# A change to a kernel

A Trainium2 kernel in raw Bass. Each change is traced through the code before it is run; then its result is given, and at the end why.

## The inputs

From the reference program:

~~~python
kernel_name = 'mk_conv_preact_d2_conv_nchw32_r4_d6d470'
~~~

The reference program's inputs, by name, type and shape:

~~~text
x: float32 [8, 32, 64, 64]
L0_conv_W_ih_f: float32 [64, 32]
L0_conv_W_hh_f: float32 [64, 16]
L0_conv_b_ih_f: float32 [64]
L0_conv_b_hh_f: float32 [64]
L0_conv_W_ih_b: float32 [64, 32]
L0_conv_W_hh_b: float32 [64, 16]
L0_conv_b_ih_b: float32 [64]
L0_conv_b_hh_b: float32 [64]
L0_conv_W_lin: float32 [32, 32]
L0_conv_b_lin: float32 [32]
L1_conv_conv_w: float32 [32, 32, 3, 3]
L1_conv_conv_b: float32 [32]
L1_conv_offx_dw_w: float32 [32, 1, 3, 3]
L1_conv_offx_dw_b: float32 [32]
L1_conv_offx_bn_g: float32 [32]
L1_conv_offx_bn_b: float32 [32]
L1_conv_offx_pw_w: float32 [9, 32, 1, 1]
L1_conv_offx_pw_b: float32 [9]
L1_conv_offy_dw_w: float32 [32, 1, 3, 3]
L1_conv_offy_dw_b: float32 [32]
L1_conv_offy_bn_g: float32 [32]
L1_conv_offy_bn_b: float32 [32]
L1_conv_offy_pw_w: float32 [9, 32, 1, 1]
L1_conv_offy_pw_b: float32 [9]
L1_conv_dscx_w: float32 [32, 32, 9]
L1_conv_dscy_w: float32 [32, 32, 9]
L1_conv_fus_w: float32 [32, 96, 1, 1]
L1_conv_fus_bn_g: float32 [32]
L1_conv_fus_bn_b: float32 [32]
~~~

## The kernel

This version passes the check below. Parts that the changes do not touch are left out, as marked.

~~~python
import concourse.bass as bass
from concourse import mybir
from contextlib import ExitStack
F32 = mybir.dt.float32
BF16 = mybir.dt.bfloat16
P = 128
Q = 4
C = 32
S = 64
PIX = S * S
L = 2 * PIX
HID = 16
K = 9
SEQ = 2 * S
DQ = Q * HID
GROUP = 4
NG = S // GROUP
ROWS = 8
CH = ROWS * S
NCH = L // CH
PAD = S + 2
PARTS = 3
ONE_ROW = 3 * C + PARTS * K
NROW = ONE_ROW + 2
HROWS = ROWS // 2
SL = HROWS * S
NSEL = Q * 4 + 2
GN_EPS = 1e-5
BN_EPS = 1e-5
GN1, GN2, BN, BNF = range(4)
(V_BLIN, V_CONVB, V_FG, V_FB, V_G1, V_G2) = range(6)
V_DWB, V_BNG, V_BNB, V_PWB = 6, 8, 10, 12
NVEC = 14
def build(nc, x, wx, whh, wlin, gate_bias, gate_ind, cw, fus, dsc, dwd, pw, dm, vec, avg, sel, pos, out):
    ACT = mybir.ActivationFunctionType
    ALU = mybir.AluOpType
    AX = mybir.AxisListType
    ds = bass.ds
    ctx = ExitStack()
    with ctx:
        def sb(name, shape, dt=F32):
            return ctx.enter_context(nc.sbuf_tensor(name, shape, dt))
        def sem(name):
            return ctx.enter_context(nc.semaphore(name))
# ... lines 45 to 61 left out
        psum = ctx.enter_context(nc.psum_tensor("psum", [P, 8 * CH], F32))
        ps = [psum[:, i * CH:(i + 1) * CH] for i in range(8)]
        xv = xs[:, :].rearrange("p (b f t) -> p b f t", b=2, f=S)
        xg = img[:, 0:L].rearrange("p (b f t) -> p b f t", b=2, f=S)
        pad = img[:, :].rearrange("p (b h w) -> p b h w", b=2, h=PAD)
        acc = seq[:, 0:L]
        hall = seq[:, 0:L].rearrange("p (f b t) -> p f b t", f=S, b=2)
        accv = acc.rearrange("p (b h w) -> p b h w", b=2, h=S)
        o = 0
        def region(n):
            nonlocal o
            o += n
            return wide[:, o - n:o]
        wx_s = region(2 * 4 * DQ).rearrange("p (d g m) -> p d g m", d=2, g=4)
        whh_s = region(4 * P).rearrange("p (g m) -> p g m", g=4)
        wlin_s = region(P)
        gb_f = region(2 * P)[0:12, :].rearrange("p (a m) -> p a m", a=2)
        gb_r = region(P)[0:12, :]
        gb_1 = region(P // 2)[0:12, :].bitcast(BF16)
        gb_2 = region(P // 2)[0:12, :].bitcast(BF16)
        gb_f32 = region(P // 2)
        gb_b = gb_f32.bitcast(BF16)
        gi_f32 = region(2 * GROUP * S)
        gi_b = gi_f32.bitcast(BF16)
        cells = region(2 * 5 * S).rearrange("p (b g n) -> p b g n", b=2, g=5)
        prod = region(2 * 2 * S).rearrange("p (b n) -> p b n", b=2)
        tc_ = region(2 * S).rearrange("p (b n) -> p b n", b=2)
        hst = region(2 * GROUP * SEQ).rearrange("p (s n) -> p s n", s=2 * GROUP)
        xst = region(2 * 2 * GROUP * SEQ).rearrange("p (s d f n) -> p s d f n", s=2, d=2, f=GROUP)
        dsc_s = region(2 * K * P)[0:C, :].rearrange("p (a k m) -> p a k m", a=2, k=K)
        f23_s = region(3 * C)[0:C, :].rearrange("p (a m) -> p a m", a=3)
        assert o <= 2 * L
        h_x = wide[:, 0:L]
        h_y = wide[:, L:2 * L]
        hxv = h_x.rearrange("p (b h w) -> p b h w", b=2, h=S)
        hyt = h_y.rearrange("p (b w h) -> p b w h", b=2, w=S)
        def hy_chunk(n, rows=slice(0, P)):
            r0 = n % (NCH // 2) * ROWS
            return hyt[rows, n // (NCH // 2), :, r0:r0 + ROWS]
        o = 0
        wcv = wc[:, :, :].rearrange("p a (k o) -> p a k o", k=K)
        xc = region(2 * SL).rearrange("p (a n) -> p a n", a=2)
        vt = region(2 * 4 * Q * SL).rearrange("p (a k q n) -> p a k q n", a=2, k=4, q=Q)
        v8 = region(2 * 2 * SL).rearrange("p (a q n) -> p a q n", a=2, q=2)
        yt = region(2 * Q * HROWS * P).rearrange("p (a q r m) -> p a q r m", a=2, q=Q, r=HROWS)
        oc = region(SL).bitcast(BF16).rearrange("p (a n) -> p a n", a=2)
        assert o <= 2 * L
        fin = h_y
# ... lines 110 to 117 left out
        ob = [offs[:, a * L:(a + 1) * L] for a in range(2)]
        x_in = [sem(f"x_in{n}") for n in range(4)]; lstm_in = sem("lstm_in"); conv_in = sem("conv_in"); misc_in = sem("misc_in")
        pos_in = sem("pos_in"); dmask_in = sem("dmask_in"); act_turn = sem("act_turn"); stored = sem("stored"); stored_pool = sem("stored_pool")
        mean_in = sem("mean_in"); mean_out = sem("mean_out"); dev_in = sem("dev_in")
        var_out = sem("var_out"); sqrt_in = sem("sqrt_in"); sqrt_out = sem("sqrt_out")
        norm_done = sem("norm_done"); link = sem("link")
        xg_ready = sem("xg_ready"); x1_act = sem("x1_act"); gb_ready = sem("gb_ready"); gb_zero = sem("gb_zero"); halved = sem("halved")
        gates_ready = [sem(f"gates_ready{b}") for b in range(2)]
        sig_ready = [sem(f"sig_ready{b}") for b in range(2)]
        prod_ready = [sem(f"prod_ready{b}") for b in range(2)]
        c_ready = [sem(f"c_ready{b}") for b in range(2)]
        tc_ready = [sem(f"tc_ready{b}") for b in range(2)]
        h_ready = [sem(f"h_ready{b}") for b in range(2)]
        xst_ready = sem("xst_ready"); x_used = sem("x_used")
        hf_stored = sem("hf_stored"); h_stored = sem("h_stored"); h_last = sem("h_last")
        pool_turn = sem("pool_turn")
        lin_ready = sem("lin_ready"); x1_ready = sem("x1_ready")
        fuse_mm = sem("fuse_mm"); zeroed = sem("zeroed"); fuse_ev = sem("fuse_ev"); pool_chain = sem("pool_chain")
        pad_zero = sem("pad_zero"); pad_ready = [sem(f"pad_ready{b}") for b in range(2)]
        conv_mm = sem("conv_mm"); conv_ev = sem("conv_ev"); hx_mm = sem("hx_mm"); hx_ev = sem("hx_ev")
        hy_mm = sem("hy_mm"); hy_ev = sem("hy_ev")
        relu_x = sem("relu_x"); relu_y = sem("relu_y")
        off_mm, part1, rest1, part2, rest2, part3 = ([sem(f"{n}{a}") for a in "xy"]
                                                     for n in ("off_mm", "part1", "rest1", "part2", "rest2", "part3"))
        y8_zero = sem("y8_zero"); y8_half = sem("y8_half"); y8_read = sem("y8_read"); v8_ready = sem("v8_ready")
        xc_ready = sem("xc_ready"); oc_ready = sem("oc_ready"); d_ready = sem("d_ready"); d_read = sem("d_read"); v_ready = sem("v_ready")
        y_ready = sem("y_ready"); y_read = sem("y_read"); y8_ready = sem("y8_ready")
        out_ready = sem("out_ready"); out_read = sem("out_read"); fin_relu = sem("fin_relu"); fin_ready = sem("fin_ready")
        def pad_rows(b, row, dy, dx, n):
            return pad[:, b, ds(row + dy, n), dx:dx + S]
        def stream_gates(b, j):
            c0 = (4 * (j // GROUP) + 2 * b) * CH
            return psum[:, c0:c0 + 2 * CH].rearrange("p (g f t) -> p g f t", g=4, f=GROUP)[:, :, j % GROUP]
        UNROLL = 2 * GROUP
        HATS = 9
        def hat_tile(par, i):
            return v8[:, par, :, :] if i == 8 else vt[:, par, i // 2, 2 * (i % 2):2 * (i % 2) + 2, :]
        USES, Y8_USE = 10, 0
        def use_bank(par, u):
            return ps[(0, 2, 1)[u % 3] if par == 0 else (2, 0, 1)[u % 3]]
        def use_free(par, u):
            return (-2, 0, -1)[u] if u < 3 else u - 2
        def hat_use(i):
            return i if i < Y8_USE else i + 1
        Y_BANK, O_BANK = (3, 4, 5, 6), 7
        PAIRS = 5
        NORM_BANK = 7
        PLACES = {0: 0, 2: 1, 1: 2}
        TURN = (0, 2, 1)
# ... lines 167 to 173 left out
        X_PLACE = {n: i for jobs in CONV_ROUNDS for i, (j, n) in enumerate(jobs) if j == 1}
        def conv_bank(m, i):
            return ps[4 * (m % 2) + i]
        ROUNDS = 4
        RC = NCH // ROUNDS
        FUSED_AT = K * C
        BY_ACT = tuple(range(1, NCH, 3))
        def by_act(n):
            return sum(1 for m in BY_ACT if m <= n)
        def by_dve(n):
            return n + 1 - by_act(n)
        block = ctx.enter_context(nc.Block())
        def load_x(queue, n, qs):
            b, rows = n // 2, slice((n % 2) * S // 2, (n % 2 + 1) * S // 2)
            for q in qs:
                queue.dma_start(xv[C * q:C * q + C, b, rows], x[2 * q + b, :, rows, :]).then_inc(x_in[n], 16)
        def store_out(queue, c, qs, landed):
            b, h0 = c // 4, 16 * (c % 4)
            for q in qs:
                queue.dma_start(out[2 * q + b, :, h0:h0 + 16, :],
                                fin.rearrange("p (b h w) -> p b h w", b=2, h=S)[C * q:C * q + C, b, h0:h0 + 16]
                                ).then_inc(landed, 16)
        @block.sync
        def _(sp):
            for n in range(4):
                load_x(sp, n, (0, 1))
            sp.dma_start(wx_s, wx).then_inc(lstm_in, 16)
            sp.dma_start(whh_s, whh).then_inc(lstm_in, 16)
            sp.dma_start(wlin_s, wlin).then_inc(lstm_in, 16)
            sp.wait_ge(lin_ready, NCH)
            sp.dma_start(dmask, dm.bitcast(BF16)).then_inc(dmask_in, 16)
            sp.wait_ge(conv_ev, NCH)
            sp.wait_ge(norm_done, BN + 1)
            for a in range(2):
                sp.dma_start(ob[a][ONE_ROW + 1:ONE_ROW + 2, :], pos.bitcast(BF16)).then_inc(pos_in, 16)
            for c in range(8):
                sp.wait_ge(fin_ready, c + 1)
                store_out(sp, c, (0, 1), stored)
            sp.wait_ge(stored, 16 * 8 * 2)
        @block.gpsimd
        def _(pool):
            chain = [0]
            def step(ins):
                chain[0] += 1
                ins.then_inc(pool_chain, 1)
                pool.wait_ge(pool_chain, chain[0])
            nc.gpsimd.memset(gi_f32, 0.0)
            nc.gpsimd.memset(gb_f32, 0.0).then_inc(gb_zero, 1)
            nc.gpsimd.memset(y8[:, :, :, :, :], 0.0).then_inc(y8_zero, 1)
            nc.gpsimd.memset(cells, 0.0)
            nc.gpsimd.memset(hst, 0.0).then_inc(zeroed, 1)
            nc.gpsimd.nop().then_inc(h_stored, 2)
            def stage_x(rows, rows_b, par):
                nc.gpsimd.tensor_copy(xst[:, par, 0].rearrange("p f (b t) -> p f b t", b=2),
                                      xg[:, :, rows, :].rearrange("p b f t -> p f b t"))
                nc.gpsimd.tensor_copy(xst[:, par, 1, ::-1].rearrange("p f (b t) -> p f b t", b=2),
                                      xg[:, :, rows_b, :].rearrange("p b f t -> p f b t")).then_inc(xst_ready, 1)
            def store_h(rows, rows_b, par, count, stores, staged):
                for b in range(2):
                    pool.wait_ge(h_ready[b], count)
                pool.wait_ge(xst_ready, staged)
                pool.sem_inc(pool_turn, 1)
                tile = hst[:, par * GROUP:(par + 1) * GROUP]
                nc.gpsimd.tensor_copy(hall[0:DQ, rows].rearrange("p f b t -> p f (b t)"), tile[0:DQ]).then_inc(hf_stored, 1)
                pool.wait_ge(hf_stored, stores)
                pool.sem_inc(pool_turn, 1)
                nc.gpsimd.tensor_copy(hall[DQ:P, rows_b].rearrange("p f b t -> p f (b t)"), tile[DQ:P, ::-1]
                                      ).then_inc(h_stored, 1)
            def halve(w, by):
                return nc.gpsimd.tensor_scalar(w, w, by, 1.0, ALU.mult, ALU.mult)
            pool.wait_ge(lstm_in, 16 * 5)
            pool.sem_inc(pool_turn, 1)
            halve(wx_s[:, :, 1:4, :], 0.5)
            halve(whh_s[:, 0, :], 0.5)
            halve(whh_s[:, 1:4, :], 0.25)
            halve(wlin_s, 0.5).then_inc(halved, 1)
            pool.wait_ge(xst_ready, 1)
            stage_x(ds(GROUP, GROUP), ds(S - 2 * GROUP, GROUP), 1)
            with pool.Fori(0, NG // 2 - 1) as it:
                for par in range(2):
                    pool.wait_ge(x_used, it * 2 + (par + 1))
                    pool.wait_ge(h_stored, it * 2 + (par + 2))
                    pool.sem_inc(pool_turn, 1)
                    stage_x(ds(it * (2 * GROUP) + (par + 2) * GROUP, GROUP),
                            ds(it * (-2 * GROUP) + (S - (par + 3) * GROUP), GROUP), par)
                    store_h(ds(it * (2 * GROUP) + par * GROUP, GROUP),
                            ds(it * (-2 * GROUP) + (S - (par + 1) * GROUP), GROUP), par,
                            it * (2 * GROUP) + ((par + 1) * GROUP + 1), it * 2 + (par + 1), it * 2 + (par + 3))
            store_h(ds(S - 2 * GROUP, GROUP), ds(GROUP, GROUP), 0, S - GROUP + 1, NG - 1, NG)
            pool.wait_ge(h_stored, 2 + NG - 1)
            pool.wait_ge(x_used, NG)
            nc.gpsimd.memset(pad[:, :, 0:PAD:PAD - 1, :], 0.0).then_inc(pad_zero, 1)
            nc.gpsimd.memset(pad[:, :, 1:1 + S, 0:PAD:PAD - 1], 0.0).then_inc(pad_zero, 1)
            for a in range(2):
                pool.wait_ge(off_mm[a], 2 * ROUNDS)
            def last_hat(par):
                nc.gpsimd.tensor_scalar(v8[:, par], v8[:, par], 1.0, 1.0, ALU.min, ALU.subtract).then_inc(v8_ready, 1)
            def chunk(a, b, r, g, fresh):
                for par in range(2):
                    if not fresh:
                        pool.wait_ge(d_ready, r * (2 * HATS) + (2 * HATS * g + HATS * par - HATS))
                    r4 = ds(r * ROWS + (1 + HROWS * par), HROWS)
                    src = pad[:, b, r4, 1:1 + S] if a == 0 else pad[:, b, 1:1 + S, r4].rearrange("p h w -> p w h")
                    nc.gpsimd.tensor_copy(oc[0:NROW, par, :], offs[0:NROW, ds(r * CH + (a * L + b * PIX + par * SL), SL)]
                                          ).then_inc(oc_ready, 1)
                    if not fresh:
                        pool.wait_ge(d_read, r * (2 * USES) + (2 * USES * g + USES * par - USES))
                    nc.gpsimd.tensor_copy(xc[:, par, :].rearrange("p (r n) -> p r n", r=HROWS), src).then_inc(xc_ready, 1)
                    if not fresh:
                        last_hat(par)
            pool.wait_ge(pos_in, 32)
            for a in range(2):
                pool.wait_ge(part3[a], 2 * ROUNDS)
            for a in range(2):
                for b in range(2):
# ... lines 289 to 291 left out
                    if g0 == NCH:
                        pool.wait_ge(y_ready, Q * 2 * NCH)
                        step(nc.gpsimd.tensor_copy(wc[:, 0, :], wc[:, 1, :]))
                    with pool.Fori(1 if g0 == 0 else 0, 8) as r:
                        chunk(a, b, r, g0, False)
            for par in range(2):
                pool.wait_ge(d_read, 2 * 2 * NCH * USES + USES * par - USES)
                last_hat(par)
            for c in range(8):
                pool.wait_ge(fin_ready, c + 1)
                store_out(pool, c, (2, 3), stored_pool)
            pool.wait_ge(stored_pool, 16 * 8 * 2)
        @block.scalar
        def _(act):
# ... lines 306 to 312 left out
            def norm_sqrt(i, n):
                act.wait_ge(sqrt_in, i + 1)
                nc.scalar.activation(nt[:, 3, 0:n], nt[:, 2, 0:n], ACT.Sqrt).then_inc(sqrt_out, 1)
            norm_sqrt(GN1, 2)
            act.wait_ge(norm_done, GN1 + 1)
            nc.scalar.activation(xg[:, 1], xv[:, 1], ACT.Identity, bias=coef[:, GN1, 1, 1:2],
                                 scale=coef[:, GN1, 0, 1:2]).then_inc(xg_ready, 1)
            act.dma_start(dsc_s, dsc).then_inc(conv_in, 16)
            act.dma_start(f23_s[:, 0:3, :], fus[1]).then_inc(conv_in, 16)
# ... lines 322 to 325 left out
            act.dma_start(sels[:, :, :], sel.bitcast(BF16)).then_inc(conv_in, 16)
            def gate_functions(b, j, count):
                act.wait_ge(gates_ready[b], count)
                nc.scalar.activation(cells[:, b, 0:4, :], stream_gates(b, j), ACT.Tanh).then_inc(sig_ready[b], 1)
            def cell_tanh(b, count):
                act.wait_ge(c_ready[b], count)
                nc.scalar.activation(tc_[:, b], cells[:, b, 4, :], ACT.Tanh, scale=0.5).then_inc(tc_ready[b], 1)
            def act_step(j, count):
                for b in range(2):
                    gate_functions(b, j, count)
                    cell_tanh(b, count)
# ... lines 337 to 362 left out
                    def evacuate(own, at):
                        src = conv_bank(m, i)[at, :]
                        if j == 2:
                            to, src = hy_chunk(n, own), src.rearrange("p (h w) -> p w h", h=ROWS)
                        else:
                            to = acc[own, n * CH:(n + 1) * CH]
                        return nc.scalar.activation(to, src, ACT.Identity, bias=bias[at, 0:1])
# ... lines 370 to 378 left out
            def relu_y_round(rd):
                v = h_y[:, rd * RC * CH:(rd + 1) * RC * CH]
                nc.scalar.activation(v, v, ACT.Relu, bias=coef[:, BN, 1, 1:2], scale=coef[:, BN, 0, 1:2]
                                     ).then_inc(relu_y, 1)
            def parts_x(rd):
                for ready, done in ((off_mm[0], part1[0]), (rest1[0], part2[0]), (rest2[0], part3[0])):
                    for n in range(2):
                        act.wait_ge(ready, 2 * rd + n + 1)
                        nc.scalar.activation(ob[0][0:ONE_ROW + 1, (RC * rd + 2 * n) * CH:(RC * rd + 2 * n + 2) * CH],
                                             psum[0:ONE_ROW + 1, 2 * n * CH:(2 * n + 2) * CH], ACT.Identity,
                                             bias=vecs[0:ONE_ROW + 1, V_PWB:V_PWB + 1]).then_inc(done, 1)
                    if done is part1[0] and rd + 1 < ROUNDS:
                        relu_y_round(rd + 1)
# ... lines 392 to 412 left out
        def _(dve):
            chain = [0]
            def step(ins):
                chain[0] += 1
                ins.then_inc(link, 1)
                dve.wait_ge(link, chain[0])
            def norm(i, n, eps, gamma, beta):
# ... lines 420 to 430 left out
                dve.wait_ge(var_out, i + 1)
                v.tensor_scalar(t[2], gv, float(eps), None, ALU.add).then_inc(sqrt_in, 1)
                dve.wait_ge(sqrt_out, i + 1)
                step(v.reciprocal(t[4], t[3]))
# ... lines 435 to 437 left out
                step(v.tensor_tensor(sc, t[4], t[5], ALU.mult))
                if gamma is not None:
                    step(v.tensor_tensor(sc, sc, gamma, ALU.mult))
                step(v.tensor_tensor(t[7], t[6], sc, ALU.mult))
                if beta is None:
                    ins = v.tensor_scalar(sh, t[7], -1.0, None, ALU.mult)
                else:
                    ins = v.tensor_tensor(sh, beta, t[7], ALU.subtract)
                ins.then_inc(norm_done, 1)
                dve.wait_ge(norm_done, i + 1)
            def stats_of(src, b, lo=0, hi=NCH // 2):
                for r in range(lo, hi):
                    n = b * (NCH // 2) + r
                    last = nc.vector.bn_stats(stats[:, n, :], src(b, r))
                return last
            def aggregate(n):
                for j in range(n):
                    k = NCH // n
                    last = nc.vector.bn_aggr(mv[:, j, :], stats[:, j * k:(j + 1) * k, :])
                step(last)
# ... lines 458 to 463 left out
            dve.wait_ge(misc_in, 32)
            norm(GN1, 2, GN_EPS, None, None)
            nc.vector.tensor_scalar(xg[:, 0], xv[:, 0], coef[:, GN1, 0, 0:1], coef[:, GN1, 1, 0:1],
                                    ALU.mult, ALU.add).then_inc(xg_ready, 1)
            dve.wait_ge(lstm_in, 16 * 5)
            dve.wait_ge(gb_zero, 1)
            step(nc.vector.tensor_tensor(gb_r, gb_f[:, 0, :], gb_f[:, 1, :], ALU.add))
            step(nc.vector.tensor_copy(gb_1, gb_r))
            step(nc.vector.scalar_tensor_tensor(gb_r, gb_1, vecs[0:12, V_G1:V_G1 + 1], gb_r, ALU.mult, ALU.add))
            step(nc.vector.tensor_copy(gb_2, gb_r))
            nc.vector.scalar_tensor_tensor(gb_b[0:12, :], gb_2, vecs[0:12, V_G2:V_G2 + 1], gb_r,
                                           ALU.mult, ALU.add).then_inc(gb_ready, 1)
            dve.wait_ge(xg_ready, 2)
            nc.vector.tensor_copy(xst[:, 0, 0].rearrange("p f (b t) -> p f b t", b=2),
                                  xg[:, :, 0:GROUP, :].rearrange("p b f t -> p f b t"))
            nc.vector.tensor_copy(xst[:, 0, 1, ::-1].rearrange("p f (b t) -> p f b t", b=2),
                                  xg[:, :, S - GROUP:S, :].rearrange("p b f t -> p f b t")).then_inc(xst_ready, 1)
            dve.wait_ge(zeroed, 1)
            for b in range(2):
                nc.vector.nop().then_inc(h_ready[b], 1)
            def cell(b, count):
                dve.wait_ge(sig_ready[b], count)
                nc.vector.scalar_tensor_tensor(prod[:, b].rearrange("p (g n) -> p g n", g=2), cells[:, b, 1:3, :], 1.0,
                                               cells[:, b, 0:5:4, :], ALU.add, ALU.mult).then_inc(prod_ready[b], 1)
                dve.wait_ge(prod_ready[b], count)
                nc.vector.scalar_tensor_tensor(cells[:, b, 4, :], prod[:, b, S:2 * S], 0.5, prod[:, b, 0:S],
                                               ALU.mult, ALU.add).then_inc(c_ready[b], 1)
            def hidden(b, j, count, group=None):
                if group is not None:
                    dve.wait_ge(h_stored, group)
                dve.wait_ge(tc_ready[b], count)
                nc.vector.scalar_tensor_tensor(hst[:, j, b * S:(b + 1) * S], cells[:, b, 3, :], 1.0, tc_[:, b],
                                               ALU.add, ALU.mult).then_inc(h_ready[b], 1)
            def dve_step(j, count, group):
                for b in range(2):
                    cell(b, count)
                    hidden(b, j, count, group if b == 0 and j % GROUP == 0 else None)
            with dve.Fori(0, S // UNROLL) as it:
                for st in range(UNROLL):
                    dve_step(st, it * UNROLL + (st + 1), it * 2 + (st // GROUP + 1))
            for b in range(2):
                dve.wait_ge(h_ready[b], S + 1)
            tile = hst[:, GROUP:2 * GROUP]
            nc.vector.tensor_copy(hall[0:DQ, S - GROUP:S].rearrange("p f b t -> p f (b t)"), tile[0:DQ])
            nc.vector.tensor_copy(hall[DQ:P, 0:GROUP].rearrange("p f b t -> p f (b t)"), tile[DQ:P, ::-1]
                                  ).then_inc(h_last, 1)
            def stats_x1(c):
                dve.wait_ge(x1_ready, 2 * by_dve(2 * c + 1))
                dve.wait_ge(x1_act, by_act(2 * c + 1))
                for b in range(2):
                    last = nc.vector.bn_stats(stats[:, b * (NCH // 2) + c, :], flat(xs)(b, c))
                return last
            for n in range(NCH):
                if n not in BY_ACT:
                    dve.wait_ge(lin_ready, n + 1)
                    for b in range(2):
# ... lines 520 to 526 left out
            aggregate(2)
            norm(GN2, 2, GN_EPS, None, None)
            dve.wait_ge(pad_zero, 2)
            nc.vector.tensor_scalar(pad[:, 0, 1:1 + S, 1:1 + S], xv[:, 0], coef[:, GN2, 0, 0:1],
                                    coef[:, GN2, 1, 0:1], ALU.mult, ALU.add).then_inc(pad_ready[0], 1)
            for m, jobs in enumerate(CONV_ROUNDS):
                for i, (j, n) in enumerate(jobs):
                    if j == 1:
                        v = h_x[:, n * CH:(n + 1) * CH]
                        dve.wait_ge(hx_mm, n + 1)
                        nc.vector.tensor_scalar(v, conv_bank(m, i)[:, :], vecs[:, V_DWB:V_DWB + 1], None, ALU.add
                                                ).then_inc(hx_ev, 1)
                for j, n in jobs:
# ... lines 540 to 550 left out
            def relu_round(rd):
                v = h_x[:, rd * RC * CH:(rd + 1) * RC * CH]
                step(nc.vector.tensor_scalar(v, v, coef[:, BN, 0, 0:1], coef[:, BN, 1, 0:1], ALU.mult, ALU.add))
                nc.vector.tensor_scalar(v, v, 0.0, None, ALU.max).then_inc(relu_x, 1)
            def parts_y(rd):
                for ready, done in ((off_mm[1], part1[1]), (rest1[1], part2[1]), (rest2[1], part3[1])):
                    for n in range(2):
                        dve.wait_ge(ready, 2 * rd + n + 1)
                        nc.vector.tensor_scalar(ob[1][0:ONE_ROW + 1, (RC * rd + 2 * n) * CH:(RC * rd + 2 * n + 2) * CH],
                                                psum[0:ONE_ROW + 1, (RC + 2 * n) * CH:(RC + 2 * n + 2) * CH],
                                                vecs[0:ONE_ROW + 1, V_PWB + 1:V_PWB + 2], None, ALU.add).then_inc(done, 1)
                    if done is part1[1] and rd + 1 < ROUNDS:
                        relu_round(rd + 1)
            relu_round(0)
            for rd in range(ROUNDS):
                parts_y(rd)
            nc.vector.nop().then_inc(out_read, 2)
            def hats(r, g, par, between=None):
                for k in range(PAIRS - 1):
                    if k == 0:
# ... lines 571 to 577 left out
                    nc.vector.tensor_scalar(v, v, 1.0, 1.0, ALU.min, ALU.subtract).then_inc(v_ready, 1)
                    if k == 2 and between is not None:
                        gather(*between)
            def evac_y(r, g, par, q):
                dve.wait_ge(y_ready, r * (2 * Q) + (g * 2 * Q + par * Q + q + 2))
                nc.vector.tensor_copy(yt[:, par, q:q + 2], psum[:, Y_BANK[q] * CH:(Y_BANK[q] + 2) * CH].rearrange(
                    "p (q r m) -> p q r m", q=2, r=HROWS)).then_inc(y_read, 1)
            def gather(a, b, r, par, count, before=None):
                dve.wait_ge(out_ready, count)
                if before is not None:
                    dve.wait_ge(out_read, count + 1)
                r4, o = ds(r * ROWS + HROWS * par, HROWS), ps[O_BANK][:, 0:SL]
                v = accv[:, b, r4, :] if a == 0 else accv[:, b, :, r4]
                o = o.rearrange("p (r n) -> p r n" if a == 0 else "p (r n) -> p n r", r=HROWS)
                nc.vector.tensor_tensor(v, o, v, ALU.add).then_inc(out_read, 1)
                if before is not None:
                    column_stats(*before)
            def column_stats(b, r):
                return nc.vector.bn_stats(stats_y[:, ds(r + b * (NCH // 2), 1), :].rearrange("p o s -> p (o s)"),
                                          accv[:, b, :, ds(r * ROWS, ROWS)])
            dve.wait_ge(part3[0], 2 * ROUNDS)
            dve.wait_ge(y8_zero, 1)
            for a in range(2):
                for b in range(2):
                    g0 = a * NCH + b * 8
                    def chunk(r, rprev, ahead):
                        if ahead:
                            before = (a, b, rprev, 1, r * 2 + 2 * g0)
                        elif g0:
                            last = (g0 // 8 - 1) % 2
                            before = ((g0 // 8 - 1) // 2, last, 7, 1, 2 * g0)
                        else:
                            before = None
                        hats(r, g0, 0, before)
                        hats(r, g0, 1, (a, b, r, 0, r * 2 + (2 * g0 + 1),
                                        None if a == 0 else (b, rprev) if ahead else (0, 7) if b == 1 else None))
                    chunk(0, None, False)
                    with dve.Fori(1, 8) as r:
                        chunk(r, r - 1, True)
            gather(1, 1, 7, 1, 2 * 2 * NCH)
# ... lines 618 to 621 left out
            for c in range(8):
                v = ds(c * (L // 8), L // 8)
                dve.wait_ge(fin_relu, c + 1)
                nc.vector.tensor_tensor(fin[:, v], fin[:, v], xs[:, v], ALU.add).then_inc(fin_ready, 1)
        @block.tensor
        def _(pe):
            mm = nc.tensor.matmul
            def norm_mm(i, n):
                m = avgs[:, 0 if i <= GN2 else 1, :]
                pe.wait_ge(mean_in, i + 1)
                mm(ps[NORM_BANK][:, 0:n], m, nt[:, 0, 0:n], start=True, stop=True).then_inc(mean_out, 1)
                pe.wait_ge(dev_in, i + 1)
                mm(ps[NORM_BANK][:, 8:8 + n], m, nt[:, 1, 0:n], start=True, stop=True).then_inc(var_out, 1)
            pe.wait_ge(misc_in, 32)
            norm_mm(GN1, 2)
            def gates_x(b, g, par, group):
                bank = ps[4 * par + 2 * b + g // 2]
                if b == 0 and g == 0:
                    pe.wait_ge(xst_ready, group)
                if g % 2 == 0:
                    for d in range(2):
                        mm(bank[DQ * d:DQ * d + DQ, :], gb_b[:, DQ * d:DQ * d + DQ],
                           gi_b[:, g * GROUP * S:(g + 2) * GROUP * S], start=True, stop=False)
                for d in range(2):
                    last = mm(bank[DQ * d:DQ * d + DQ, (g % 2) * GROUP * S:(g % 2 + 1) * GROUP * S], wx_s[:, d, g, :],
                              xst[:, par, d, :, b * S:(b + 1) * S], start=False, stop=(g % 2 == 1))
                if b == 1 and g == 3:
                    last.then_inc(x_used, 1)
            def gates_h(b, j, count):
                pe.wait_ge(h_ready[b], count)
                gates = stream_gates(b, j)
                for g in range(4):
                    for d in range(2):
                        half = slice(DQ * d, DQ * d + DQ)
                        last = mm(gates[half, g], whh_s[:, g, half],
                                  hst[:, (j - 1) % UNROLL, b * S:(b + 1) * S], start=False, stop=True,
                                  skip_group_check=True)
                last.then_inc(gates_ready[b], 1)
            pe.wait_ge(lstm_in, 16 * 5)
            pe.wait_ge(gb_ready, 1)
            pe.wait_ge(halved, 1)
            for b in range(2):
                for g in range(4):
                    gates_x(b, g, 0, 1)
            def pe_step(j, count, group):
                for b in range(2):
                    gates_h(b, j, count)
                    if group is not None:
                        gates_x(b, j % GROUP, 1 - j // GROUP, group)
            for st in range(UNROLL):
                pe_step(st, st + 1, st // GROUP + 2)
            with pe.Fori(1, NG // 2 - 1) as it:
                for st in range(UNROLL):
                    pe_step(st, it * UNROLL + (st + 1), it * 2 + (st // GROUP + 2))
            FUSED = (2, 3, 0)
            def fuse(t):
                at = FUSED_AT if t == K - 1 else (t % 4) * P
                mm(ps[FUSED[t // 4]][:, at:at + P], cw_s[:, t, :], fus_s, start=(t % 4 == 0 and t < K - 1), stop=(t % 4 == 3))
                if t == K - 1:
                    mm(ps[1][:, K * C:K * C + 1], fus_s, vecs[:, V_CONVB:V_CONVB + 1], start=False, stop=False)
                for a in range(2):
                    last = mm(ps[a][:, t * C:(t + 1) * C], dsc_s[:, a, t, :], f23_s[:, a, :], start=(t == 0), stop=(t == K - 1))
                    if t == K - 1:
                        last.then_inc(fuse_mm, 1)
            for st in range(GROUP):
                pe_step(st, S - UNROLL + st + 1, NG)
            pe.wait_ge(conv_in, 16 * 7)
            taps = 0
            for st in range(GROUP, UNROLL):
                for b in range(2):
                    gates_h(b, st, S - UNROLL + st + 1)
                    if (st, b) != (GROUP, 0):
                        fuse(taps)
                        taps += 1
            while taps < K:
                fuse(taps)
                taps += 1
            pe.wait_ge(h_stored, 2 + NG - 1)
            pe.wait_ge(h_last, 1)
            for n in range(NCH):
                if n >= 3:
                    pe.wait_ge(x1_ready, 2 * by_dve(n - 3))
                    pe.wait_ge(x1_act, by_act(n - 3))
                last = mm(ps[4 + n % 3], wlin_s, seq[:, n * 4 * SEQ:(n + 1) * 4 * SEQ], start=True, stop=n not in BY_ACT)
                if n in BY_ACT:
                    last = mm(ps[4 + n % 3], avgs[:, 2, :], xv[:, :, 4 * n:4 * n + 4, :].rearrange("p b f t -> p f b t"),
                              start=False, stop=True)
                last.then_inc(lin_ready, 1)
            norm_mm(GN2, 2)
# ... lines 711 to 714 left out
            for m, jobs in enumerate(CONV_ROUNDS):
# ... lines 716 to 721 left out
                for t in range(K):
                    for i, (j, n) in enumerate(jobs):
                        b, r0 = n // (NCH // 2), n % (NCH // 2) * ROWS
                        for q in range(Q):
                            rows, to = slice(C * q, C * q + C), (q + i) % Q
                            w = cwf[rows, t, rows] if j == 0 else dwd_s[rows, j - 1, t, :]
                            last = mm(conv_bank(m, i)[C * to:C * to + C, :], w,
                                      pad[rows, b, r0 + t // 3:r0 + t // 3 + ROWS, t % 3:t % 3 + S],
                                      start=(t == 0), stop=(t == K - 1))
                        if t == K - 1:
# ... lines 732 to 735 left out
            for rd in range(ROUNDS):
# ... lines 737 to 739 left out
                for n in range(RC):
# ... lines 741 to 744 left out
                    for a in range(2):
                        for q in range(Q):
                            at = (q + (X_PLACE[b * NCH // 2 + n0 + n] if a == 0 else PLACES[2])) % Q
                            rows = slice(C * at, C * at + C)
                            rhs = (hxv if a == 0 else hyt)[rows, b, r0, :]
                            last = mm(ps[RC * a + n][C * q:C * q + C, :], pws[rows, a, :], rhs, start=True, stop=True)
                        if n % 2 == 1:
                            last.then_inc(off_mm[a], 1)
                for m, (ready, done) in enumerate(((part1, rest1), (part2, rest2))):
                    for n in range(RC):
                        for a in range(2):
                            if n % 2 == 0:
                                pe.wait_ge(ready[a], 2 * rd + n // 2 + 1)
                            last = mm(ps[RC * a + n][0:ONE_ROW + 1, :], dmask[:, m, :],
                                      ob[a][0:ONE_ROW + 1, (RC * rd + n) * CH:(RC * rd + n + 1) * CH],
                                      start=False, stop=True, skip_group_check=True)
                            if n % 2 == 1:
                                last.then_inc(done[a], 1)
            COLUMN_TILES = [slice(C * j, C * j + C) for j in range(4)]
            def free_bank(s, slots, par, u):
                if not (isinstance(s, int) and (s + slots) * USES + use_free(par, u) <= 0):
                    pe.wait_ge(d_read, s * USES + (slots * USES + use_free(par, u)))
            def dist(s, slots, par, i):
                free_bank(s, slots, par, hat_use(i))
                if hat_use(i) == Y8_USE + 3:
                    pe.wait_ge(y8_read, s + (slots + 1))
                bank = use_bank(par, hat_use(i))
                for e in range(2):
                    k = 4 * Q + e if i == 8 else 4 * (2 * (i % 2) + e) + i // 2
                    for c in COLUMN_TILES:
                        last = mm(bank[c, e * SL:(e + 1) * SL], sels[:, k, c], oc[0:NROW, par, :],
                                  start=(e == 0), stop=(e == 1))
                last.then_inc(d_ready, 1)
# ... lines 778 to 782 left out
                def ninth(tiles, r8):
                    for q, e in tiles:
                        c, at = slice(C * q, C * q + C), (2 * r8 + q // 2) * C
                        last = mm(use_bank(par, Y8_USE)[S * e:S * e + S, at:at + C], xc[c, par, r8 * S:(r8 + 1) * S],
                                  wcv[c, 0, 8, :], start=(r8 == 0 and tiles == first), stop=True, skip_group_check=True)
                    if r8 == HROWS - 1:
                        last.then_inc(y8_half if tiles == first else y8_ready, 1)
                def eight(tiles, r):
                    for q, e in tiles:
                        c = slice(C * q, C * q + C)
                        last = mm(ps[Y_BANK[q]][S * e:S * e + S, r * P:(r + 1) * P], xc[c, par, r * S:(r + 1) * S],
                                  wcv[c, 0, e:8:2, :], start=(r == 0), stop=(r == HROWS - 1))
                        done[q] += 1
                        if done[q] == 2 * HROWS:
                            last.then_inc(y_ready, 1)
# ... lines 798 to 816 left out
            GROUPS = HROWS * 5
            GROUPS_AFTER = (0, 2, 2, 3, 2, 3, 2, 3, 3, 0)
            def product(s, slots, par, group):
                k, r = group // HROWS, group % HROWS
                if group == 0:
# ... lines 822 to 837 left out
            def copies(s, slots):
                pe.wait_ge(xc_ready, s + (slots + 1))
                pe.wait_ge(oc_ready, s + (slots + 1))
            def uses(s, slots, par, us, ahead):
                for u in us:
                    if u == USES - 1 and ahead:
                        copies(s, slots + 2)
                    if u != Y8_USE:
                        dist(s, slots + 1, 1 - par, u - 1)
                    g0 = sum(GROUPS_AFTER[:u])
                    for group in range(g0, g0 + GROUPS_AFTER[u]):
                        product(s, slots, par, group)
            SPLIT = 4
            def head(s, slots, par):
                project(s, slots + 1, 1 - par)
                uses(s, slots, par, range(SPLIT), True)
            def tail(s, slots, par, ahead=True):
                uses(s, slots, par, range(SPLIT, USES), ahead)
# ... lines 856 to 874 left out
def layout(inputs):
# ... lines 876 to 957 left out
    pos = np.tile(np.arange(S), L // S)[None].astype(f)
# ... lines 959 to 961 left out
def kernel(**inputs):
# ... lines 963 to 968 left out
    for name, a in layout(inputs).items():
        a = _np.ascontiguousarray(a)
        arrays[f"in_{name}_dram"] = a
        args[name] = nc.dram_tensor(f"in_{name}_dram", a.shape, _mybir.dt.from_np(a.dtype), kind="ExternalInput").ap()
    args["fus"] = (args["fus"], args.pop("f23"))
    out = nc.dram_tensor("out_0_dram", (2 * Q, C, S, S), _mybir.dt.float32, kind="ExternalOutput").ap()
# ... lines 975 to 978 left out
~~~

## The check

Each version is built for the chip and then run in the instruction-level simulator with its race detector on. The run must end, and the outputs must be finite and agree with the reference within bounds. A version can fail by a data race, a semaphore race, a deadlock, NaN or inf, wrong values, a read of memory that it has not written, or a refusal by the build. The simulator fills memory that was never written with NaN and refuses most reads of bytes that still belong to an earlier tile. The race detector takes semaphore waits and drains, with what follows from them, as order. Queue order serves between TensorE's matmuls and transposes, except in the row-tile case below; on another engine it does not order a compute instruction's write after an earlier compute instruction's read, whatever the distance. It also counts as data races, when nothing orders them, two engines on one PSUM bank and 32-partition quadrant, reads included; two matmuls from different row tiles of one tiling mode into one bank and quadrant; and two Pool instructions in which different Q7 cores both read or both write the same 16 partitions, the cores being counted from each operand's start partition. A wait on an engine's compute instruction covers its earlier compute instructions. Most reads of SBUF or PSUM bytes last written under another tensor's name are refused, padding included.

## Change 1, to the kernel above

~~~diff
--- before.py
+++ after.py
@@ -87,7 +87,7 @@
         prod = region(2 * 2 * S).rearrange("p (b n) -> p b n", b=2)
         tc_ = region(2 * S).rearrange("p (b n) -> p b n", b=2)
         hst = region(2 * GROUP * SEQ).rearrange("p (s n) -> p s n", s=2 * GROUP)
-        xst = region(2 * 2 * GROUP * SEQ).rearrange("p (s d f n) -> p s d f n", s=2, d=2, f=GROUP)
+        xst = region(2 * 2 * GROUP * SEQ).rearrange("p (s d b f t) -> p s d b f t", s=2, d=2, b=2, f=GROUP)
         dsc_s = region(2 * K * P)[0:C, :].rearrange("p (a k m) -> p a k m", a=2, k=K)
         f23_s = region(3 * C)[0:C, :].rearrange("p (a m) -> p a m", a=3)
         assert o <= 2 * L
@@ -128,8 +128,8 @@
         c_ready = [sem(f"c_ready{b}") for b in range(2)]
         tc_ready = [sem(f"tc_ready{b}") for b in range(2)]
         h_ready = [sem(f"h_ready{b}") for b in range(2)]
-        xst_ready = sem("xst_ready"); x_used = sem("x_used")
-        hf_stored = sem("hf_stored"); h_stored = sem("h_stored"); h_last = sem("h_last")
+        xst_ready = [sem(f"xst_ready{par}") for par in range(2)]; x_used = sem("x_used")
+        h_stored = [sem(f"h_stored{par}") for par in range(2)]; h_last = sem("h_last")
         pool_turn = sem("pool_turn")
         lin_ready = sem("lin_ready"); x1_ready = sem("x1_ready")
         fuse_mm = sem("fuse_mm"); zeroed = sem("zeroed"); fuse_ev = sem("fuse_ev"); pool_chain = sem("pool_chain")
@@ -149,6 +149,7 @@
             c0 = (4 * (j // GROUP) + 2 * b) * CH
             return psum[:, c0:c0 + 2 * CH].rearrange("p (g f t) -> p g f t", g=4, f=GROUP)[:, :, j % GROUP]
         UNROLL = 2 * GROUP
+        STORE = 16 * (1 + GROUP)
         HATS = 9
         def hat_tile(par, i):
             return v8[:, par, :, :] if i == 8 else vt[:, par, i // 2, 2 * (i % 2):2 * (i % 2) + 2, :]
@@ -200,6 +201,23 @@
             sp.dma_start(wx_s, wx).then_inc(lstm_in, 16)
             sp.dma_start(whh_s, whh).then_inc(lstm_in, 16)
             sp.dma_start(wlin_s, wlin).then_inc(lstm_in, 16)
+            def stage_x(group):
+                for d, f0 in ((0, group * GROUP), (1, S - (group + 1) * GROUP)):
+                    sp.dma_start(xst[:, group % 2, d], xg[:, :, f0:f0 + GROUP, :]).then_inc(xst_ready[group % 2], 16)
+            def store_h(group):
+                f0, tile = group * GROUP, hst[:, group % 2 * GROUP:(group % 2 + 1) * GROUP]
+                for b in range(2):
+                    sp.wait_ge(h_ready[b], (group + 1) * GROUP + 1)
+                sp.dma_start(hall[0:DQ, f0:f0 + GROUP].rearrange("p f b t -> p f (b t)"), tile[0:DQ]).then_inc(h_stored[group % 2], 16)
+                for j in range(GROUP):
+                    sp.dma_start(hall[DQ:P, S - 1 - f0 - j].rearrange("p b t -> p (b t)"), tile[DQ:P, j]).then_inc(h_stored[group % 2], 16)
+            sp.wait_ge(xg_ready, 2)
+            stage_x(1)
+            for group in range(NG - 1):
+                if group + 2 < NG:
+                    sp.wait_ge(x_used, group + 1)
+                    stage_x(group + 2)
+                store_h(group)
             sp.wait_ge(lin_ready, NCH)
             sp.dma_start(dmask, dm.bitcast(BF16)).then_inc(dmask_in, 16)
             sp.wait_ge(conv_ev, NCH)
@@ -222,23 +240,8 @@
             nc.gpsimd.memset(y8[:, :, :, :, :], 0.0).then_inc(y8_zero, 1)
             nc.gpsimd.memset(cells, 0.0)
             nc.gpsimd.memset(hst, 0.0).then_inc(zeroed, 1)
-            nc.gpsimd.nop().then_inc(h_stored, 2)
-            def stage_x(rows, rows_b, par):
-                nc.gpsimd.tensor_copy(xst[:, par, 0].rearrange("p f (b t) -> p f b t", b=2),
-                                      xg[:, :, rows, :].rearrange("p b f t -> p f b t"))
-                nc.gpsimd.tensor_copy(xst[:, par, 1, ::-1].rearrange("p f (b t) -> p f b t", b=2),
-                                      xg[:, :, rows_b, :].rearrange("p b f t -> p f b t")).then_inc(xst_ready, 1)
-            def store_h(rows, rows_b, par, count, stores, staged):
-                for b in range(2):
-                    pool.wait_ge(h_ready[b], count)
-                pool.wait_ge(xst_ready, staged)
-                pool.sem_inc(pool_turn, 1)
-                tile = hst[:, par * GROUP:(par + 1) * GROUP]
-                nc.gpsimd.tensor_copy(hall[0:DQ, rows].rearrange("p f b t -> p f (b t)"), tile[0:DQ]).then_inc(hf_stored, 1)
-                pool.wait_ge(hf_stored, stores)
-                pool.sem_inc(pool_turn, 1)
-                nc.gpsimd.tensor_copy(hall[DQ:P, rows_b].rearrange("p f b t -> p f (b t)"), tile[DQ:P, ::-1]
-                                      ).then_inc(h_stored, 1)
+            for par in range(2):
+                nc.gpsimd.nop().then_inc(h_stored[par], STORE)
             def halve(w, by):
                 return nc.gpsimd.tensor_scalar(w, w, by, 1.0, ALU.mult, ALU.mult)
             pool.wait_ge(lstm_in, 16 * 5)
@@ -247,20 +250,6 @@
             halve(whh_s[:, 0, :], 0.5)
             halve(whh_s[:, 1:4, :], 0.25)
             halve(wlin_s, 0.5).then_inc(halved, 1)
-            pool.wait_ge(xst_ready, 1)
-            stage_x(ds(GROUP, GROUP), ds(S - 2 * GROUP, GROUP), 1)
-            with pool.Fori(0, NG // 2 - 1) as it:
-                for par in range(2):
-                    pool.wait_ge(x_used, it * 2 + (par + 1))
-                    pool.wait_ge(h_stored, it * 2 + (par + 2))
-                    pool.sem_inc(pool_turn, 1)
-                    stage_x(ds(it * (2 * GROUP) + (par + 2) * GROUP, GROUP),
-                            ds(it * (-2 * GROUP) + (S - (par + 3) * GROUP), GROUP), par)
-                    store_h(ds(it * (2 * GROUP) + par * GROUP, GROUP),
-                            ds(it * (-2 * GROUP) + (S - (par + 1) * GROUP), GROUP), par,
-                            it * (2 * GROUP) + ((par + 1) * GROUP + 1), it * 2 + (par + 1), it * 2 + (par + 3))
-            store_h(ds(S - 2 * GROUP, GROUP), ds(GROUP, GROUP), 0, S - GROUP + 1, NG - 1, NG)
-            pool.wait_ge(h_stored, 2 + NG - 1)
             pool.wait_ge(x_used, NG)
             nc.gpsimd.memset(pad[:, :, 0:PAD:PAD - 1, :], 0.0).then_inc(pad_zero, 1)
             nc.gpsimd.memset(pad[:, :, 1:1 + S, 0:PAD:PAD - 1], 0.0).then_inc(pad_zero, 1)
@@ -474,10 +463,8 @@
             nc.vector.scalar_tensor_tensor(gb_b[0:12, :], gb_2, vecs[0:12, V_G2:V_G2 + 1], gb_r,
                                            ALU.mult, ALU.add).then_inc(gb_ready, 1)
             dve.wait_ge(xg_ready, 2)
-            nc.vector.tensor_copy(xst[:, 0, 0].rearrange("p f (b t) -> p f b t", b=2),
-                                  xg[:, :, 0:GROUP, :].rearrange("p b f t -> p f b t"))
-            nc.vector.tensor_copy(xst[:, 0, 1, ::-1].rearrange("p f (b t) -> p f b t", b=2),
-                                  xg[:, :, S - GROUP:S, :].rearrange("p b f t -> p f b t")).then_inc(xst_ready, 1)
+            nc.vector.tensor_copy(xst[:, 0, 0], xg[:, :, 0:GROUP, :])
+            nc.vector.tensor_copy(xst[:, 0, 1], xg[:, :, S - GROUP:S, :]).then_inc(xst_ready[0], 32)
             dve.wait_ge(zeroed, 1)
             for b in range(2):
                 nc.vector.nop().then_inc(h_ready[b], 1)
@@ -490,7 +477,7 @@
                                                ALU.mult, ALU.add).then_inc(c_ready[b], 1)
             def hidden(b, j, count, group=None):
                 if group is not None:
-                    dve.wait_ge(h_stored, group)
+                    dve.wait_ge(h_stored[j // GROUP], group)
                 dve.wait_ge(tc_ready[b], count)
                 nc.vector.scalar_tensor_tensor(hst[:, j, b * S:(b + 1) * S], cells[:, b, 3, :], 1.0, tc_[:, b],
                                                ALU.add, ALU.mult).then_inc(h_ready[b], 1)
@@ -500,7 +487,7 @@
                     hidden(b, j, count, group if b == 0 and j % GROUP == 0 else None)
             with dve.Fori(0, S // UNROLL) as it:
                 for st in range(UNROLL):
-                    dve_step(st, it * UNROLL + (st + 1), it * 2 + (st // GROUP + 1))
+                    dve_step(st, it * UNROLL + (st + 1), it * STORE + STORE)
             for b in range(2):
                 dve.wait_ge(h_ready[b], S + 1)
             tile = hst[:, GROUP:2 * GROUP]
@@ -634,17 +621,17 @@
                 mm(ps[NORM_BANK][:, 8:8 + n], m, nt[:, 1, 0:n], start=True, stop=True).then_inc(var_out, 1)
             pe.wait_ge(misc_in, 32)
             norm_mm(GN1, 2)
-            def gates_x(b, g, par, group):
+            def gates_x(b, g, par, staged):
                 bank = ps[4 * par + 2 * b + g // 2]
                 if b == 0 and g == 0:
-                    pe.wait_ge(xst_ready, group)
+                    pe.wait_ge(xst_ready[par], staged * 32)
                 if g % 2 == 0:
                     for d in range(2):
                         mm(bank[DQ * d:DQ * d + DQ, :], gb_b[:, DQ * d:DQ * d + DQ],
                            gi_b[:, g * GROUP * S:(g + 2) * GROUP * S], start=True, stop=False)
                 for d in range(2):
                     last = mm(bank[DQ * d:DQ * d + DQ, (g % 2) * GROUP * S:(g % 2 + 1) * GROUP * S], wx_s[:, d, g, :],
-                              xst[:, par, d, :, b * S:(b + 1) * S], start=False, stop=(g % 2 == 1))
+                              xst[:, par, d, b, ::1 - 2 * d, :], start=False, stop=(g % 2 == 1))
                 if b == 1 and g == 3:
                     last.then_inc(x_used, 1)
             def gates_h(b, j, count):
@@ -663,16 +650,16 @@
             for b in range(2):
                 for g in range(4):
                     gates_x(b, g, 0, 1)
-            def pe_step(j, count, group):
+            def pe_step(j, count, staged):
                 for b in range(2):
                     gates_h(b, j, count)
-                    if group is not None:
-                        gates_x(b, j % GROUP, 1 - j // GROUP, group)
+                    if staged is not None:
+                        gates_x(b, j % GROUP, 1 - j // GROUP, staged)
             for st in range(UNROLL):
-                pe_step(st, st + 1, st // GROUP + 2)
+                pe_step(st, st + 1, st // GROUP + 1)
             with pe.Fori(1, NG // 2 - 1) as it:
                 for st in range(UNROLL):
-                    pe_step(st, it * UNROLL + (st + 1), it * 2 + (st // GROUP + 2))
+                    pe_step(st, it * UNROLL + (st + 1), it + (st // GROUP + 1))
             FUSED = (2, 3, 0)
             def fuse(t):
                 at = FUSED_AT if t == K - 1 else (t % 4) * P
@@ -684,7 +671,7 @@
                     if t == K - 1:
                         last.then_inc(fuse_mm, 1)
             for st in range(GROUP):
-                pe_step(st, S - UNROLL + st + 1, NG)
+                pe_step(st, S - UNROLL + st + 1, NG // 2)
             pe.wait_ge(conv_in, 16 * 7)
             taps = 0
             for st in range(GROUP, UNROLL):
@@ -696,7 +683,8 @@
             while taps < K:
                 fuse(taps)
                 taps += 1
-            pe.wait_ge(h_stored, 2 + NG - 1)
+            pe.wait_ge(h_stored[0], (NG // 2 + 1) * STORE)
+            pe.wait_ge(h_stored[1], NG // 2 * STORE)
             pe.wait_ge(h_last, 1)
             for n in range(NCH):
                 if n >= 3:
~~~

### Trace

1. Diff, in order.
- `xst` view: (s d f n) becomes (s d b f t), same size.
- Semaphores: `xst_ready` becomes two and `h_stored` becomes two; `hf_stored` goes.
- `STORE` = 16*(1+4) = 80.
- SP gains `stage_x` and `store_h` as DMAs, for 15 groups.
- Pool loses both helpers, their loop and the `h_stored` wait before the `pad` memsets; its nop now adds 80 to each `h_stored[par]`.
- DVE: the group 0 copies drop the reversal and add 32 to `xst_ready[0]`; `hidden` waits on `h_stored[j // GROUP]`.
- PE: `gates_x` waits `xst_ready[par]` for `staged * 32` and reads `xst[:, par, d, b, ::1 - 2 * d, :]`; the final waits are split by parity.

2. Shapes of `xst`. The region holds 2*2*4*128 = 2048 elements; s=2, d=2, b=2, f=4 leaves t=64. `xst[:, par, d]` is [128,2,4,64], equal to `xg[:, :, f0:f0+4, :]`. The PE operand is [128,4,64], 256 columns, into a 256-column slice. Closed.

3. Is the backward order kept? The old copy put row S-(g+1)*4+i into slot 3-i, so column block f held row S-(g+1)*4+3-f. The new tile keeps row i in slot i and the matmul reads slot 3-f: the same row. For d=0 the slice is `::1`. The start is element-aligned, dim 0 alone carries partitions, and the backward step is -64 elements along the row, well within a 16-bit step. The Trainium skill's SBUF page describes later dims as element steps along the partition and measures a backward one on VectorE; it measures none on TensorE's moving operand. The operand form leaves a small doubt only.

4. Hidden state. `store_h` takes group g, row j from `tile[DQ:P, j]` to `hall[DQ:P, S-1-4g-j]`. The old code put tile row 3-i at S-(g+1)*4+i, which for j=3-i is S-1-4g-j. For g=0, j=0..3 go to rows 63..60; for g=14 they go to 7..4. DVE's last copy fills 3..0, and 60..63 in the forward half. Both sides are [64,128]; the forward copy is [64,4,128]. Right.

5. Would an SP DMA have to cast? `hst` and `xst` lie in `wide`, whose parts become BF16 only by `bitcast`. `seq` is a matmul operand beside the F32 `wlin_s`, in the same group as `avgs` with `xv`, which points to F32. The declarations of `img` and `seq` are among lines 45 to 61, left out; the `sb` default is F32. The Trainium skill's DMA page allows casts only from GpSimd, so a BF16 `img` would be refused; nothing printed suggests one.

6. `xst_ready` counts. Parity 0: DVE gives 32, groups 2,4,...,14 give 32 each, ending at 256. Parity 1: groups 1,3,...,15 end at 256. PE: initial group 0 waits 32. Steps 0..3 stage group 1 with staged 1, waiting 32 on parity 1; steps 4..7 group 2 with staged 2, waiting 64. Trip it=1: group 3 waits 64, group 4 waits 96. Trip it=6: group 13 waits 224, group 14 waits 256. The trailing steps take group 15 with `NG // 2` = 8, waiting 256. All equal the full count of the group needed.

7. Can a later DMA fill such a count early? `stage_x(4)` stands behind `x_used >= 3`, raised by the last matmul of group 2, after PE's wait for 64. `stage_x(2)` stands behind `x_used >= 1`, after PE's wait for 32. `stage_x(3)` stands behind 2, after PE's wait for 32 on parity 1. The two DMAs of one group share a semaphore, but only their full 32 is waited for. Closed, and the same chain orders the overwrite of each `xst` slot after PE's reads and after the previous writer.

8. Source of the staging. SP waits `xg_ready >= 2`, so both DVE's half and ACT's half of `xg` are written. Does Pool overwrite `img` while a DMA still reads it? Pool now waits only `x_used >= 16`. That is group 15's last matmul, after PE's waits for 256 on both parities, so all DMAs reading `xg` have landed. DVE's own reads of `xg` precede its increment of 32 and are covered too.

9. `h_stored` counts. Pool's nop gives 80 on each. A store is one forward DMA plus four backward, 80. DVE it=0: waits 80 on each. It=1: `h_stored[0]` >= 160 needs group 0's five DMAs; `[1]` >= 160 needs group 1's. It=7: both 640, that is 80 plus seven stores (groups 0..12 and 1..13). Final PE waits: parity 0 has stores 0,2,...,14, eight, 9*80 = 720; parity 1 has seven, 8*80 = 640. Both match.

10. Can other increments meet these waits? Group 2's stores need `h_ready` >= 13, which DVE reaches only after its wait for 160. Group 0's stores need 5, reached after DVE's wait for 80 that only the nop can meet; group 1's likewise. The nop is sequencer-only and may fire before the memset of `hst` ends, but DVE waits `zeroed` before its first `h_ready` increment. No semaphore race.

11. Store reads. `h_ready[b]` starts at 1, so (group+1)*4+1 says every step of the group is written: 5 for g=0, 61 for g=14. DVE's overwrite two groups later waits for the full store. The 15 destinations in `hall` are disjoint.

12. Deadlock on SP's in-order program? SP's LSTM loads precede `xg_ready`. Group 0: `x_used >= 1` needs PE's first eight `gates_x`, fed by DVE, Pool's `halved` and loads already issued. Then `store_h(0)` waits 5. Group 1: `x_used >= 2` arrives in PE step 3; `stage_x(3)` is issued before `store_h(1)`, and PE needs it at step 8. DVE's group 2 needs `store_h(0)`, already issued. Group 13: `stage_x(15)` waits `x_used >= 14`, then `store_h(13)`. Group 14 only stores. Pool no longer takes part, and no cycle appears.

13. Reuse of `wide` and `seq`. PE waits both `h_stored` totals and `h_last` before `wlin_s`; `h_x` and `h_y` are written from later conv matmuls. Reads of `hst` by DMA are finished then. Removing Pool's `h_stored` wait leaves no reader exposed.

14. Semaphore rule. The Trainium skill's DMA rules say to dedicate a semaphore and that it be 0 at first DMA use. `xst_ready[0]` holds 32 and `h_stored[par]` 80 by then. The increments are multiples of 16 and ordered as in steps 7 and 10, so the values come out exact; only an unseen builder check could object. The net gain is one semaphore.

15. Weighing: no printed line gives a fault. The riskiest new access is the DMA read of `hst` beside DVE's reuse of the slot, closed by `dve.wait_ge(h_stored[j // GROUP], group)` with exact counts; next is the `pad` memset, closed by `pool.wait_ge(x_used, NG)`. Remaining doubt lies in the mixed semaphores and the undeclared dtype of `img`. The forecast is a pass.

Verdict before the run: it passes the check (chance of passing: 84 in 100).

### Result

The version passed the check. It also gave the right result on a Trainium2 chip.

## Why change 1 passed

A near version failed with a semaphore race:

~~~text
SemaphoreRace: PE (I-2425) waits for semaphore $137 xst_ready >= 32, which can be met by SP (I-64) (incremented it to 16), DVE (I-1414) (incremented it to 48) and also by DVE (I-1414) (incremented it to 48), SP (I-65) (incremented it to 64): on hardware the wait may pass after either.
~~~

From that version to this one (the hunks that bear on the fault; 5 others are left out):

~~~diff
--- before.py
+++ after.py
@@ -129,6 +129,6 @@
         tc_ready = [sem(f"tc_ready{b}") for b in range(2)]
         h_ready = [sem(f"h_ready{b}") for b in range(2)]
-        xst_ready = sem("xst_ready"); x_used = sem("x_used")
-        h_stored = sem("h_stored"); h_last = sem("h_last")
+        xst_ready = [sem(f"xst_ready{par}") for par in range(2)]; x_used = sem("x_used")
+        h_stored = [sem(f"h_stored{par}") for par in range(2)]; h_last = sem("h_last")
         pool_turn = sem("pool_turn")
         lin_ready = sem("lin_ready"); x1_ready = sem("x1_ready")
@@ -204,12 +204,12 @@
             def stage_x(group):
                 for d, f0 in ((0, group * GROUP), (1, S - (group + 1) * GROUP)):
-                    sp.dma_start(xst[:, group % 2, d], xg[:, :, f0:f0 + GROUP, :]).then_inc(xst_ready, 16)
+                    sp.dma_start(xst[:, group % 2, d], xg[:, :, f0:f0 + GROUP, :]).then_inc(xst_ready[group % 2], 16)
             def store_h(group):
                 f0, tile = group * GROUP, hst[:, group % 2 * GROUP:(group % 2 + 1) * GROUP]
                 for b in range(2):
                     sp.wait_ge(h_ready[b], (group + 1) * GROUP + 1)
-                sp.dma_start(hall[0:DQ, f0:f0 + GROUP].rearrange("p f b t -> p f (b t)"), tile[0:DQ]).then_inc(h_stored, 16)
+                sp.dma_start(hall[0:DQ, f0:f0 + GROUP].rearrange("p f b t -> p f (b t)"), tile[0:DQ]).then_inc(h_stored[group % 2], 16)
                 for j in range(GROUP):
-                    sp.dma_start(hall[DQ:P, S - 1 - f0 - j].rearrange("p b t -> p (b t)"), tile[DQ:P, j]).then_inc(h_stored, 16)
+                    sp.dma_start(hall[DQ:P, S - 1 - f0 - j].rearrange("p b t -> p (b t)"), tile[DQ:P, j]).then_inc(h_stored[group % 2], 16)
             sp.wait_ge(xg_ready, 2)
             stage_x(1)
@@ -464,5 +465,5 @@
             dve.wait_ge(xg_ready, 2)
             nc.vector.tensor_copy(xst[:, 0, 0], xg[:, :, 0:GROUP, :])
-            nc.vector.tensor_copy(xst[:, 0, 1], xg[:, :, S - GROUP:S, :]).then_inc(xst_ready, 32)
+            nc.vector.tensor_copy(xst[:, 0, 1], xg[:, :, S - GROUP:S, :]).then_inc(xst_ready[0], 32)
             dve.wait_ge(zeroed, 1)
             for b in range(2):
@@ -621,8 +622,8 @@
             pe.wait_ge(misc_in, 32)
             norm_mm(GN1, 2)
-            def gates_x(b, g, par, group):
+            def gates_x(b, g, par, staged):
                 bank = ps[4 * par + 2 * b + g // 2]
                 if b == 0 and g == 0:
-                    pe.wait_ge(xst_ready, group * 32)
+                    pe.wait_ge(xst_ready[par], staged * 32)
                 if g % 2 == 0:
                     for d in range(2):
@@ -650,14 +651,14 @@
                 for g in range(4):
                     gates_x(b, g, 0, 1)
-            def pe_step(j, count, group):
+            def pe_step(j, count, staged):
                 for b in range(2):
                     gates_h(b, j, count)
-                    if group is not None:
-                        gates_x(b, j % GROUP, 1 - j // GROUP, group)
+                    if staged is not None:
+                        gates_x(b, j % GROUP, 1 - j // GROUP, staged)
             for st in range(UNROLL):
-                pe_step(st, st + 1, st // GROUP + 2)
+                pe_step(st, st + 1, st // GROUP + 1)
             with pe.Fori(1, NG // 2 - 1) as it:
                 for st in range(UNROLL):
-                    pe_step(st, it * UNROLL + (st + 1), it * 2 + (st // GROUP + 2))
+                    pe_step(st, it * UNROLL + (st + 1), it + (st // GROUP + 1))
             FUSED = (2, 3, 0)
             def fuse(t):
~~~

The change could most easily have broken at PE's first wait for staged `x`. Group 0 is staged by DVE with one increment of 32; group 1 by two SP DMAs of 16 each. SP waits only `xg_ready` before `stage_x(1)`, so nothing orders the two stagings.

In the near version both fed one `xst_ready`. The message names two ways to meet PE's wait for 32: SP's 16 with DVE's step to 48, or DVE's 48 with SP's second DMA at 64. The value 32 therefore named no particular writer. SP's two DMAs alone also sum to 32, so PE could have read group 0's slot before DVE filled it; that order is not run.

The line that prevents it is `xst_ready = [sem(f"xst_ready{par}") for par in range(2)]`, with `.then_inc(xst_ready[group % 2], 16)` and `.then_inc(xst_ready[0], 32)`. Parity 0 then gets only DVE's 32 until `stage_x(2)`, which stands behind `sp.wait_ge(x_used, group + 1)`, itself after PE's wait. PE waits `staged * 32`, the full count each time.

The rule comes from the message, and the Trainium skill's DMA page backs it: two DMAs in flight on one semaphore can fill each other's count, so where nothing orders the writers, a remedy is a semaphore of its own for each in-flight slot that a wait counts alone. `h_stored` is split likewise; no message covers its shared form.

The trace in hindsight. The forecast was right. Steps 6 and 7 decided it, with step 10 for the stores: counts recomputed to 256, 256, 720 and 640 hold. Step 7 starts at `stage_x(4)` and `stage_x(2)`, and never says outright that groups 0 and 1 are staged unordered, which is the near version's fault; its parity counts in step 6 still close it. Step 5 rested on left-out lines for the dtype of `img`; step 3 left the backward step on TensorE's moving operand open; step 14 left mixed DVE and DMA increments on one semaphore open. The simulator pass and the right result on the chip settle all three for this kernel.

To carry over. When staging moves to DMAs while another engine still stages the first tile, check whether two unordered writers raise one semaphore. Where a wait counts only one of them and nothing orders the two, giving each in-flight slot its own, with every wait at the full count of that slot, cures it.
